# A change to a kernel

A Trainium2 kernel in raw Bass. Each change is traced through the code before it is run; then its result is given, and at the end why.

## The inputs

The reference program's inputs, by name, type and shape:

~~~text
x: float32 [8, 112, 512]
ctx_1024: float32 [8, 375, 256]
L0_attn_wq: float32 [512, 512]
L0_attn_wk: float32 [512, 512]
L0_attn_wv: float32 [512, 512]
L0_attn_wo: float32 [512, 512]
L0_xattn_Wq: float32 [512, 2048]
L0_xattn_Wk: float32 [256, 2048]
L0_xattn_Wv: float32 [256, 2048]
L0_xattn_Wo: float32 [2048, 512]
L0_xattn_gq: float32 [128]
L0_xattn_gk: float32 [128]
L0_ffn_gate_w: float32 [8, 512]
L0_ffn_gate_bias: float32 [8]
L0_ffn_shared_gw: float32 [1408, 512]
L0_ffn_shared_dw: float32 [512, 704]
L0_ffn_up_w: float32 [8, 704, 512]
L0_ffn_down_w: float32 [8, 512, 352]
~~~

## The kernel

This version passes the check below. Parts that the changes do not touch are left out, as marked.

~~~python
from contextlib import ExitStack
import concourse.bass as bass
from concourse import mybir
F32 = mybir.dt.float32
F32R = mybir.dt.float32r
U32 = mybir.dt.uint32
ALU = mybir.AluOpType
ACT = mybir.ActivationFunctionType
AX_X = mybir.AxisListType.X
P = 128
BANK = 512
B, T, D = 8, 112, 512
TOK = B * T
DC = D // P
HALF = B // 2
HT = HALF * T
# ... lines 17 to 19 left out
SA_HEADS, SA_DH, WINDOW = 16, 32, 64
QUAD = P // SA_DH
QUADS = SA_HEADS // QUAD
SA_SCALE = float(SA_DH) ** -0.5
XA_HEADS, XA_DH = 16, 128
KV, CD = 375, 256
CC = CD // P
KT_N = 3
KT = KV // KT_N
KVP = KV + 1
PAIRS = XA_HEADS // 2
PW = 2 * XA_DH
# ... lines 32 to 34 left out
HID_TILES = [(0, P), (P, P), (2 * P, HID - 2 * P)]
HC = len(HID_TILES)
UPS = 2 * HC
TILES = TOK // P
UNIT_W = DC * 2 * HID + HC * D
CHUNK = 2 * HID
SLOT_TILES = 2 * TOK // P + EXPERTS - 1
HPAD = HC * P
def hold(eng, sem, i, per, n):
    if isinstance(i, int) and i * per + n <= 0:
        return
    eng.wait_ge(sem, i * per + n)
# ... lines 47 to 56 stand in the diff
    if len(raw.shape) == 3:
        zeros = zeros.unsqueeze(2)
    return pool.tensor_tensor(hi, raw, zeros.broadcast_to(list(raw.shape)), ALU.add)
def three_products(pe, out, st_hi, st_lo, mv_hi, mv_lo, first, last):
    pe.matmul(out, st_hi, mv_hi, start=first, stop=False)
    pe.matmul(out, st_lo, mv_hi, start=False, stop=False)
    return pe.matmul(out, st_hi, mv_lo, start=False, stop=last)
def layer_norm_stages(env, sem, x, rows, tiles, groups=1):
    st, mv, rstd, half = env["ln_stats"], env["ln_mv"], env["ln_rstd"], env["neg_half"]
    ends = [tiles * (g + 1) // groups for g in range(groups)]
# ... lines 67 to 70 left out
    def power(pool):
        start = 0
        for g, end in enumerate(ends):
# ... lines 74 to 79 left out
    def apply(dve):
        for t in range(tiles):
            dve.wait_ge(sem["ln_pow"], 1 + sum(t >= end for end in ends))
            dve.tensor_scalar(x[0:rows, t, :], x[0:rows, t, :], mv[0:rows, t, 0:1], rstd[0:rows, t:t + 1],
                              ALU.subtract, ALU.mult).then_inc(sem["ln_done"], 1)
    return stat, power, apply
def turn_stages(nc, env, sem, norm_done, banks):
    resid, hi, lo, ident = env["resid"], env["xT_hi"], env["xT_lo"], env["ident"]
# ... lines 88 to 95 left out
    def high(act, b):
        act.wait_ge(sem["turned"], b + 1)
        act.copy(hi[:, :, b * T:(b + 1) * T], views[b % 2]).then_inc(sem["turn_hi"], 1)
    def low(dve, b):
        dve.wait_ge(sem["turn_hi"], b + 1)
        dve.tensor_tensor(lo[:, :, b * T:(b + 1) * T], views[b % 2], hi[:, :, b * T:(b + 1) * T].bitcast(F32),
                          ALU.subtract).then_inc(sem["turn_lo"], 1)
    return turn, high, low
LN_SEMS = ["ln_stat", "ln_mean", "ln_eps", "ln_pow", "ln_done"]
TURN_SEMS = ["turned", "turn_hi", "turn_lo"]
def self_attention(nc, env, xT, x, ctxT, wvT, w_quads):
    LAG, HEAD = 4, 5
# ... lines 108 to 111 left out
    with ExitStack() as es:
        def sb(name, shape, dt=F32):
            return es.enter_context(nc.sbuf_tensor("sa_" + name, shape, dt))
        def ps(name, shape):
            return es.enter_context(nc.psum_tensor("sa_" + name, shape, F32))
# ... lines 117 to 127 left out
        probsT = sb("probsT", [P, 2, QUAD * T])
# ... lines 129 to 132 left out
        scores_ps = ps("scores_ps", [P, QUAD, BANK])
# ... lines 134 to 142 left out
        sem = {n: es.enter_context(nc.semaphore("sa_" + n)) for n in names}
        block = es.enter_context(nc.Block())
        def split_qk_hi(pool, i, q):
            hold(pool, sem["qk_loaded"], i, 16, 16 * (q + 1))
            hold(pool, sem["proj_ready"], i, 4, 4 * q)
            round_high(pool, w_hi[:, 0:2, :], w_raw[:, 0:2, :], env["zero"]).then_inc(sem["qk_hi_done"], 1)
        def split_wo_hi(pool, i, q):
            hold(pool, sem["wo_loaded"], i, 16, 16 * (q + 1))
            hold(pool, sem["y_ready"], i, B, B * q)
            round_high(pool, w_hi[:, 2, :], w_raw[:, 2, :], env["zero"]).then_inc(sem["wo_hi_done"], 1)
# ... lines 153 to 158 left out
        def _(sp):
            for c in range(DC):
                sp.dma_start(wv_raw[:, c, :], wvT[:, c, :]).then_inc(sem[f"wv_{c}_loaded"], 16)
                sp.dma_start(xT_raw[:, c, :], xT[:, c, :]).then_inc(sem[f"xT_{c}_loaded"], 16)
# ... lines 163 to 174 left out
        def _(pool):
            pool.memset(ident[:], 0.0).then_inc(sem["consts_set"], 1)
            pool.memset(mask[:], 0.0).then_inc(sem["consts_set"], 1)
            pool.memset(env["neg_half"][:], -0.5).then_inc(sem["consts_set"], 1)
            pool.memset(env["ones"][:], 1.0).then_inc(sem["consts_set"], 1)
            pool.memset(env["zero"][:], 0.0).then_inc(sem["consts_set"], 1)
# ... lines 181 to 187 left out
            for half in range(2):
                cols = slice(half * (B // 2) * KV, (half + 1) * (B // 2) * KV)
                pool.wait_ge(sem["ctx_loaded"], 16 * (half + 1))
                round_high(pool, ctx_hi[:, :, cols], ctx_raw[:], env["zero"]).then_inc(sem["ctx_hi_done"], 1)
                pool.wait_ge(sem["ctx_hi_done"], half + 1)
                pool.tensor_tensor(ctx_lo[:, :, cols], ctx_raw[:], ctx_hi[:, :, cols].bitcast(F32),
                                   ALU.subtract).then_inc(sem["ctx_lo_done"], 1)
# ... lines 195 to 201 left out
        def _(act):
            for c in range(DC):
                act.wait_ge(sem[f"wv_{c}_loaded"], 16)
                act.copy(wv_hi[:, c, :], wv_raw[:, c, :]).then_inc(sem["wv_hi_done"], 1)
                act.wait_ge(sem[f"xT_{c}_loaded"], 16)
                act.copy(xT_hi[:, c, :], xT_raw[:, c, :]).then_inc(sem["xT_hi_done"], 1)
            for b in range(B):
                act.wait_ge(sem["v_ready"], b + 1)
                act.copy(V[0:T, b, :], scores_ps[0:T, b % QUAD, :]).then_inc(sem["v_copied"], 1)
            def proj_out(i, p):
# ... lines 212 to 214 left out
                act.copy(dst[:, g * HT:(g + 1) * HT], proj_ps[:, 0:HT]).then_inc(sem["proj_copied"], 1)
            proj_out(0, 0)
            proj_out(0, 1)
            def slot(s, i):
                u = s - 4
                if u >= 0:
                    hold(act, sem["oT_ready"], i, B, u + 1)
                    hold(act, sem["y_ready"], i, B, u - 1)
                    act.copy(oT_hi[:, u % 2, :], o_ps[:, 0:T]).then_inc(sem["oT_hi_done"], 1)
                u = s - 2
                if 0 <= u < N:
                    hold(act, sem["probsT_ready"], i, B, u + 1)
                    hold(act, sem["o_ready"], i, B, u - 1)
                    act.copy(probsT[0:T, u % 2, :], probsT_ps[0:T, 0:QUAD * T]).then_inc(sem["probsT_copied"], 1)
# ... lines 229 to 232 left out
                if u < N:
                    hold(act, sem["negmax_ready"], i, B, u + 1)
                    hold(act, sem["probsT_ready"], i, B, u - 3)
# ... lines 236 to 241 left out
        def _(dve):
            for c in range(DC):
                dve.wait_ge(sem["wv_hi_done"], c + 1)
                dve.tensor_tensor(wv_lo[:, c, :], wv_raw[:, c, :], wv_hi[:, c, :].bitcast(F32),
                                  ALU.subtract).then_inc(sem["wv_lo_done"], 1)
                dve.wait_ge(sem["xT_hi_done"], c + 1)
                dve.tensor_tensor(xT_lo[:, c, :], xT_raw[:, c, :], xT_hi[:, c, :].bitcast(F32),
                                  ALU.subtract).then_inc(sem["xT_lo_done"], 1)
            def split_qk_lo(i, q):
                hold(dve, sem["qk_hi_done"], i, 1, q + 1)
                dve.tensor_tensor(w_lo[:, 0:2, :], w_raw[:, 0:2, :], w_hi[:, 0:2, :].bitcast(F32),
                                  ALU.subtract).then_inc(sem["qk_lo_done"], 1)
            def split_wo_lo(i, q):
                hold(dve, sem["wo_hi_done"], i, 1, q + 1)
                dve.tensor_tensor(w_lo[:, 2, :], w_raw[:, 2, :], w_hi[:, 2, :].bitcast(F32),
                                  ALU.subtract).then_inc(sem["wo_lo_done"], 1)
# ... lines 258 to 261 left out
            def slot(s, i):
                u = s - 4
                if u >= 0:
                    hold(dve, sem["oT_hi_done"], i, B, u + 1)
                    dve.tensor_tensor(oT_lo[:, u % 2, :], o_ps[:, 0:T], oT_hi[:, u % 2, :].bitcast(F32),
                                      ALU.subtract).then_inc(sem["oT_lo_done"], 1)
# ... lines 268 to 287 left out
                if 0 <= u < N:
                    hold(dve, sem["o_ready"], i, B, u + 1)
# ... lines 290 to 296 left out
                if u >= 0:
                    hold(dve, sem["y_ready"], i, B, u + 1)
                    hold(dve, sem["y_added"], i, B, u)
                    dve.tensor_tensor(resid[0:T, u % B, :], resid[0:T, u % B, :], y_ps[0:T, :],
                                      ALU.add).then_inc(sem["y_added"], 1)
                    if u == N - B + 1:
                        ln_stat(dve, 0)
                    if u > N - B:
                        dve.wait_ge(sem["y_added"], u + 1)
# ... lines 306 to 308 left out
        def _(pe):
            for start in range(0, B, QUAD):
                for c in range(DC):
                    pe.wait_ge(sem["wv_lo_done"], c + 1)
                    pe.wait_ge(sem["xT_lo_done"], c + 1)
                    for b in range(start, start + QUAD):
                        if start and c == 0:
                            pe.wait_ge(sem["v_copied"], b - QUAD + 1)
                        cols = slice(b * T, (b + 1) * T)
# ... lines 318 to 335 left out
            def slot(s, i):
# ... lines 337 to 341 left out
                if u < N:
                    hold(pe, sem["proj_copied"], i, 4, 4 * (u // B) + 2 * (u % B // HALF) + 2)
                    hold(pe, sem["masked_done"], i, B, u)
                    cols = slice(u % B * T, (u % B + 1) * T)
                    for r in range(QUAD):
                        rows = slice(r * SA_DH, (r + 1) * SA_DH)
                        mm = pe.matmul(scores_ps[0:T, r, 0:T], qT[rows, cols], kT[rows, cols], start=True, stop=True)
                    mm.then_inc(sem["scores_ready"], 1)
                u = s - 2
                if 0 <= u < N:
# ... lines 352 to 355 left out
                    mm.then_inc(sem["probsT_ready"], 1)
# ... lines 357 to 360 left out
                if 0 <= u < N:
                    hold(pe, sem["probsT_copied"], i, B, u + 1)
                    hold(pe, sem["oT_lo_done"], i, B, u)
                    for r in range(QUAD):
                        head = (i + u // B) * P + r * SA_DH
                        mm = pe.matmul(o_ps[0:T, r * SA_DH:(r + 1) * SA_DH], probsT[0:T, u % 2, r * T:(r + 1) * T],
                                       V[0:T, u % B, bass.ds(head, SA_DH)], start=True, stop=True)
                    mm.then_inc(sem["o_ready"], 1)
                u = s - 4
                if u >= 0:
                    hold(pe, sem["wo_lo_done"], i, 1, u // B + 1)
                    hold(pe, sem["oT_lo_done"], i, B, u + 1)
                    hold(pe, sem["y_added"], i, B, u)
                    three_products(pe, y_ps[0:T, :], oT_hi[:, u % 2, :], oT_lo[:, u % 2, :], w_hi[:, 2, :], w_lo[:, 2, :],
# ... lines 375 to 382 stand in the diff
    ln_power, ln_apply = layer_norm_stages(env, env["self_norm"], resid, T, B)[1:]
    next_stat = layer_norm_stages(env, env["cross_norm"], resid, T, B)[0]
    with ExitStack() as es:
        def sb(name, shape, dt=F32):
            return es.enter_context(nc.sbuf_tensor("xa_" + name, shape, dt))
        def ps(name, shape):
            return es.enter_context(nc.psum_tensor("xa_" + name, shape, F32))
# ... lines 390 to 395 left out
        gain_in, gain = sb("gain_in", [P, 2]), sb("gain", [P, 1])
        qT_hi, qT_lo = sb("qT_hi", [P, 2, TOK], F32R), sb("qT_lo", [P, 2, TOK], F32R)
        q_sq = sb("q_sq", [P, 2, HT])
        q_ms, q_scale = sb("q_ms", [P, 2, 2, HALF]), sb("q_scale", [P, 2, 2, HALF])
        k_sq, k_hat = sb("k_sq", [P, KT_N * PW]), sb("k_hat", [P, KT_N * PW])
# ... lines 401 to 409 stand in the diff
        row_sum, inv_sum = sb("row_sum", [P, 2, 2]), sb("inv_sum", [P, 2, 2])
        k01_ps = ps("k01_ps", [P, BANK])
        k2_ps = ps("k2_ps", [P, BANK])
        c_ps = ps("c_ps", [P, BANK])
        turn_ps = ps("turn_ps", [P, 2, BANK])
        scores_ps = ps("scores_ps", [P, 2, BANK])
        y_ps = ps("y_ps", [P, BANK])
        names = """wq_loaded wk_loaded wv_loaded wo_loaded gains_loaded gain_ready pads_set
            wq_hi_done wq_lo_done wk_hi_done wk_lo_done wv_hi_done wv_lo_done wo_hi_done wo_lo_done
# ... lines 419 to 426 stand in the diff
        def split_hi(pool, i, q, name, raw, hi, done, per, count):
            hold(pool, sem[name + "_loaded"], i, 16, 16 * (q + 1))
            hold(pool, sem[done], i, per, count)
            round_high(pool, hi[:], raw[:], env["zero"]).then_inc(sem[name + "_hi_done"], 1)
        def split_lo(dve, i, q, name, raw, hi, lo):
            hold(dve, sem[name + "_hi_done"], i, 1, q + 1)
            dve.tensor_tensor(lo[:], raw[:], hi[:].bitcast(F32), ALU.subtract).then_inc(sem[name + "_lo_done"], 1)
        def proj_after(s):
            p = {1: 2, 3: 3, 5: 4, 7: 5}.get(s % B)
            if p is None or 4 * (s // B) + p >= 4 * PAIRS:
                return None
            return 4 * (s // B) + p
        def squares_after(s):
            k = {0: 0, 4: 1}.get(s % B)
            if s == 0 or k is None or 2 * (s // B) + k >= 2 * PAIRS:
# ... lines 442 to 447 left out
        c_view = c_ps[:, 0:CC * 2 * T].rearrange("p (c h t) -> p c h t", c=CC, h=2)
        o_view = y_ps[:, 0:4 * T].rearrange("p (h t) -> p h t", h=2)
        @block.sync
        def _(sp):
            loads = ((wk_raw, "wk", slice(4 * PW, 6 * PW)), (wv_raw, "wv", slice(6 * PW, 8 * PW)),
                     (wq_raw, "wq", slice(0, 4 * PW)), (wo_raw, "wo", slice(8 * PW, 12 * PW)))
            for raw, name, cols in loads:
# ... lines 455 to 472 stand in the diff
                load_weights(i + 1, "wv")
                load_nat(3, i, 3)
                load_weights(i + 1, "wo")
                for u in range(4, B + 2):
                    load_nat(u % B, i, u)
            for u in range(N - B + 2, N):
                load_nat(u % B, 0, u)
        @block.gpsimd
        def _(pool):
            pool.memset(kT_hi[:, :, KV:KVP].bitcast(F32), 0.0).then_inc(sem["pads_set"], 1)
            pool.memset(kT_lo[:, :, KV:KVP].bitcast(F32), 0.0).then_inc(sem["pads_set"], 1)
            pool.memset(sum_eps[:], XA_DH * RMS_EPS).then_inc(sem["pads_set"], 1)
            ln_power(pool)
            split_hi(pool, 0, 0, "wk", wk_raw, wk_hi, "k_ready", B, 0)
            split_hi(pool, 0, 0, "wq", wq_raw, wq_hi, "q_ready", 4, 0)
# ... lines 488 to 490 left out
            def query_scale(i, k):
# ... lines 492 to 494 left out
                pool.tensor_tensor(q_scale[0:T, g], q_ms[0:T, g], env["neg_half"][0:T, 0:2 * HALF].rearrange(
                    "p (a b) -> p a b", a=2), ALU.pow).then_inc(sem["q_scale_done"], 1)
            def slot(s, i):
                if s % B == 5 and s // B + 1 < PAIRS:
                    q = s // B + 1
                    split_hi(pool, i, q, "wq", wq_raw, wq_hi, "q_ready", 4, 4 * q)
                    split_lo(pool, i, q, "wq", wq_raw, wq_hi, wq_lo)
                if s % B == 3 and s // B < PAIRS:
                    split_hi(pool, i, s // B, "wv", wv_raw, wv_hi, "o_ready", HALF, HALF * (s // B))
                if s % B == 4 and s // B < PAIRS:
                    split_hi(pool, i, s // B, "wo", wo_raw, wo_hi, "y_ready", B, B * (s // B))
                u = s
                if u < N:
                    hold(pool, sem["kss_done"], i, B, u + 1)
                    pool.tensor_tensor(k_ms[0:KT, :], k_ss[0:KT, :], sum_eps[0:KT, :], ALU.add).then_inc(sem["kms_done"], 1)
                    hold(pool, sem["kms_done"], i, B, u + 1)
                    hold(pool, sem["khat_done"], i, 2 * B, 2 * u)
                    pool.tensor_tensor(k_inv[0:KT, :], k_ms[0:KT, :], env["neg_half"][0:KT, 0:2 * KT_N],
                                       ALU.pow).then_inc(sem["kinv_done"], 1)
                if s % B == 7 and s // B + 1 < PAIRS:
# ... lines 515 to 520 stand in the diff
                                       inv_sum[0:T, u % 2, :].unsqueeze(2).broadcast_to([T, 2, KV]),
                                       ALU.mult).then_inc(sem["probs_done"], 1)
                k = squares_after(s)
                if k is not None:
                    query_scale(i, k)
                if s == 0:
                    query_scale(0, 0)
            run_slots(pool, slot, HEAD, LAG, PAIRS)
        @block.scalar
        def _(act):
            def queries_out(i, p):
                g, h = p // 2 % 2, p % 2
                hold(act, sem["q_ready"], i, 4, p + 1)
                act.activation(qT_hi[:, h, g * HT:(g + 1) * HT], y_ps[:, 0:HT], ACT.Copy,
# ... lines 535 to 538 left out
            def slot(s, i):
                u = s - 3
                if 0 <= u < N:
                    hold(act, sem["c_ready"], i, B, u + 1)
                    if u % 2 == 0:
                        hold(act, sem["o_ready"], i, HALF, u // 2)
                    act.copy(cT_hi[:, :, :, u % 2 * T:(u % 2 + 1) * T], c_view).then_inc(sem["cT_hi_done"], 1)
                u = s
                if u < N:
                    hold(act, sem["k_ready"], i, 2 * B, 2 * u + 1)
                    hold(act, sem["kss_done"], i, B, u)
                    act.activation(k_sq[0:KT, 0:2 * PW], k01_ps[0:KT, :], ACT.Square).then_inc(sem["k_sq_done"], 1)
                u = s - 1
                if 0 <= u < N:
                    hold(act, sem["kT_ready"], i, B, u + 1)
                    act.copy(kT_hi[:, :, 0:KV], turn_ps[:, :, 0:KV]).then_inc(sem["kT_hi_done"], 1)
                u = s
# ... lines 556 to 566 stand in the diff
                    hold(act, sem["probsT_ready"], i, B, u - 1)
                    for h in range(2):
                        act.activation(probs[0:T, u % 2, h, :], scores_ps[0:T, h, 0:KV], ACT.Exp,
                                       bias=bias[0:T, u % 2, h:h + 1],
                                       scale=q_scale[0:T, u % B // HALF, h, u % HALF:u % HALF + 1],
                                       accum_out=row_sum[0:T, u % 2, h:h + 1]).then_inc(sem["exp_done"], 1)
                j = joined_in(s)
                if j is not None:
                    hold(act, sem["o_ready"], i, HALF, j + 1)
                    hold(act, sem["y_ready"], i, B, 2 * j)
                    act.copy(oT_hi[:], o_view).then_inc(sem["oT_hi_done"], 1)
# ... lines 578 to 586 left out
            run_slots(act, slot, HEAD, LAG, PAIRS)
        @block.vector
        def _(dve):
            ln_apply(dve)
            split_lo(dve, 0, 0, "wk", wk_raw, wk_hi, wk_lo)
            def queries_out(i, p):
                g, h = p // 2 % 2, p % 2
                cols = slice(g * HT, (g + 1) * HT)
                hold(dve, sem["q_sq_done"], i, 4, p + 1)
                dve.scalar_tensor_tensor(out=qT_lo[:, h, cols], in0=y_ps[:, 0:HT], scalar=gain[:, 0:1],
                                         in1=qT_hi[:, h, cols].bitcast(F32), op0=ALU.mult,
                                         op1=ALU.subtract).then_inc(sem["q_lo_done"], 1)
            def mean_squares(i, k):
                hold(dve, sem["qss_ready"], i, 2, k + 1)
                hold(dve, sem["q_scale_done"], i, 2, k - 1)
                dve.tensor_scalar(q_ms[0:T, k % 2].rearrange("p a b -> p (a b)"), y_ps[0:T, 0:2 * HALF], XA_DH * RMS_EPS,
                                  None, ALU.add).then_inc(sem["qms_done"], 1)
            def slot(s, i):
                u = s - 3
                if 0 <= u < N:
                    hold(dve, sem["cT_hi_done"], i, B, u + 1)
                    part = slice(u % 2 * T, (u % 2 + 1) * T)
                    dve.tensor_tensor(cT_lo[:, :, :, part], c_view, cT_hi[:, :, :, part].bitcast(F32),
                                      ALU.subtract).then_inc(sem["cT_lo_done"], 1)
                u = s - 1
                if 0 <= u < N:
                    hold(dve, sem["kT_hi_done"], i, B, u + 1)
                    dve.tensor_tensor(kT_lo[:, :, 0:KV], turn_ps[:, :, 0:KV], kT_hi[:, :, 0:KV].bitcast(F32),
                                      ALU.subtract).then_inc(sem["kT_lo_done"], 1)
                u = s - 5
                if 0 <= u < N:
                    hold(dve, sem["y_ready"], i, B, u + 1)
                    hold(dve, sem["y_added"], i, B, u)
                    dve.tensor_tensor(resid[0:T, u % B, :], resid[0:T, u % B, :], y_ps[0:T, :],
                                      ALU.add).then_inc(sem["y_added"], 1)
                    if u >= N - B:
                        dve.wait_ge(sem["y_added"], u + 1)
                        next_stat(dve, u % B)
                u = s
                if u < N:
                    hold(dve, sem["k_sq_done"], i, 2 * B, 2 * u + 2)
                    hold(dve, sem["kms_done"], i, B, u)
                    dve.tensor_reduce(k_ss[0:KT, :], k_sq[0:KT, :].rearrange("p (a d) -> p a d", d=XA_DH), AX_X,
                                      ALU.add).then_inc(sem["kss_done"], 1)
                u = s - 1
                if 0 <= u < N:
                    hold(dve, sem["scores_ready"], i, B, u + 1)
                    hold(dve, sem["bias_ready"], i, B, u)
                    dve.tensor_reduce(row_max[0:T, u % 2, :], scores_ps[0:T, :, 0:KV], AX_X, ALU.max).then_inc(sem["max_done"], 1)
                    hold(dve, sem["max_done"], i, B, u + 1)
                    hold(dve, sem["q_scale_done"], i, 2, 2 * (u // B) + u % B // HALF + 1)
                    hold(dve, sem["exp_done"], i, 2 * B, 2 * (u - 1))
                    dve.scalar_tensor_tensor(out=bias[0:T, u % 2, :], in0=row_max[0:T, u % 2, :], scalar=-1.0,
                                             in1=q_scale[0:T, u % B // HALF, :, u % HALF], op0=ALU.mult,
# ... lines 641 to 649 stand in the diff
                    hold(dve, sem["kT_ready"], i, B, u)
                    dve.tensor_tensor(k_hat[0:KT, 0:2 * PW].rearrange("p (a d) -> p a d", d=XA_DH),
                                      k01_ps[0:KT, :].rearrange("p (a d) -> p a d", d=XA_DH),
                                      k_inv[0:KT, 0:4].unsqueeze(2).broadcast_to([KT, 4, XA_DH]),
                                      ALU.mult).then_inc(sem["khat_done"], 1)
                    dve.tensor_tensor(k_hat[0:KT, 2 * PW:3 * PW].rearrange("p (a d) -> p a d", d=XA_DH),
                                      k2_ps[0:KT, 0:PW].rearrange("p (a d) -> p a d", d=XA_DH),
                                      k_inv[0:KT, 4:6].unsqueeze(2).broadcast_to([KT, 2, XA_DH]),
# ... lines 658 to 663 left out
                if s % B == 3 and s // B < PAIRS:
                    split_lo(dve, i, s // B, "wv", wv_raw, wv_hi, wv_lo)
                if s % B == 4 and s // B < PAIRS:
                    split_lo(dve, i, s // B, "wo", wo_raw, wo_hi, wo_lo)
                if s % B == 7 and s // B + 1 < PAIRS:
                    split_lo(dve, i, s // B + 1, "wk", wk_raw, wk_hi, wk_lo)
                j = joined_in(s)
                if j is not None:
                    hold(dve, sem["oT_hi_done"], i, HALF, j + 1)
                    dve.tensor_tensor(oT_lo[:], o_view, oT_hi[:].bitcast(F32), ALU.subtract).then_inc(sem["oT_lo_done"], 1)
# ... lines 674 to 679 left out
                if s == 0:
                    for b in range(B):
                        turn_low(dve, b)
                    split_lo(dve, 0, 0, "wq", wq_raw, wq_hi, wq_lo)
# ... lines 684 to 687 left out
            run_slots(dve, slot, HEAD, LAG, PAIRS)
        @block.tensor
        def _(pe):
            def project(out, u, tile, w_hi, w_lo):
                cols = slice(u % B * KV + tile * KT, u % B * KV + (tile + 1) * KT)
                for c in range(CC):
                    mm = three_products(pe, out, ctx_hi[:, c, cols], ctx_lo[:, c, cols], w_hi[:, c, :], w_lo[:, c, :],
                                        c == 0, c == CC - 1)
                return mm
            def queries(i, p):
# ... lines 698 to 700 left out
                for c in range(DC):
                    w = slice(h * XA_DH, (h + 1) * XA_DH)
                    mm = three_products(pe, y_ps[:, 0:HT], wq_hi[:, c, w], wq_lo[:, c, w],
# ... lines 704 to 706 left out
            def sum_squares(i, k):
                hold(pe, sem["q_sq_done"], i, 4, 2 * k + 2)
                hold(pe, sem["q_lo_done"], i, 4, 2 * k + 2)
                for h in range(2):
                    for b in range(HALF):
                        at = h * HALF + b
                        mm = pe.matmul(y_ps[0:T, at:at + 1], q_sq[:, h, b * T:(b + 1) * T], env["ones"][:, 0:1],
# ... lines 714 to 729 stand in the diff
                hold(pe, sem["cT_lo_done"], i, B, 2 * j + 2)
                hold(pe, sem["y_added"], i, B, s - 4)
                for h in range(2):
                    w = slice(h * XA_DH, (h + 1) * XA_DH)
                    for c in range(CC):
                        mm = three_products(pe, o_view[:, h], wv_hi[:, c, w], wv_lo[:, c, w], cT_hi[:, c, h], cT_lo[:, c, h],
                                            c == 0, c == CC - 1)
                mm.then_inc(sem["o_ready"], 1)
            def slot(s, i):
                u = s
                if u < N:
                    hold(pe, sem["wk_lo_done"], i, 1, u // B + 1)
                    hold(pe, sem["khat_done"], i, 2 * B, 2 * u)
                    project(k01_ps[0:KT, 0:PW], u, 0, wk_hi, wk_lo)
                    project(k01_ps[0:KT, PW:2 * PW], u, 1, wk_hi, wk_lo).then_inc(sem["k_ready"], 1)
# ... lines 745 to 752 stand in the diff
                            mm = pe.transpose(turn_ps[:, h, t * KT:(t + 1) * KT], k_hat[0:KT, at:at + XA_DH], ident[0:KT, 0:KT])
                    mm.then_inc(sem["kT_ready"], 1)
                u = s - 5
                if 0 <= u < N:
                    hold(pe, sem["wo_lo_done"], i, 1, u // B + 1)
                    hold(pe, sem["oT_lo_done"], i, HALF, u // 2 + 1)
                    read_out(s, i)
                    part = slice(u % 2 * T, (u % 2 + 1) * T)
                    for h in range(2):
                        mm = three_products(pe, y_ps[0:T, :], oT_hi[:, h, part], oT_lo[:, h, part], wo_hi[:, h, :],
                                            wo_lo[:, h, :], h == 0, h == 1)
                    mm.then_inc(sem["y_ready"], 1)
                u = s
                if u < N:
# ... lines 767 to 779 stand in the diff
                    hold(pe, sem["probs_done"], i, B, u + 1)
# ... lines 781 to 788 stand in the diff
                                              ident[0:T, 0:T])
                    mm.then_inc(sem["probsT_ready"], 1)
                p, k, j = proj_after(s), squares_after(s), joined_in(s)
                if p is not None:
                    hold(pe, sem["y_added"], i, B, s - 4)
# ... lines 794 to 799 left out
                if k is not None:
                    hold(pe, sem["y_added"], i, B, s - 4)
                    if j is not None:
                        hold(pe, sem["oT_lo_done"], i, HALF, j + 1)
# ... lines 804 to 811 left out
            def read_out(s, i):
                hold(pe, sem["y_added"], i, B, s - 5)
# ... lines 814 to 819 left out
            run_slots(pe, slot, HEAD, LAG, PAIRS)
def experts(nc, env, gateT, gate_bias, w_units, sorted_x, sorted_y, out):
    resid, xT_hi, xT_lo, ident = env["resid"], env["xT_hi"], env["xT_lo"], env["ident"]
# ... lines 823 to 826 left out
    with ExitStack() as es:
        def sb(name, shape, dt=F32):
            return es.enter_context(nc.sbuf_tensor("ex_" + name, shape, dt))
        def ps(name, shape):
            return es.enter_context(nc.psum_tensor("ex_" + name, shape, F32))
# ... lines 832 to 845 left out
        before, every = sb("before", [P, P]), sb("every", [P, P])
# ... lines 847 to 859 left out
        turn_ps = ps("turn_ps", [P, 2, BANK])
# ... lines 861 to 867 left out
        sem = {n: es.enter_context(nc.semaphore("ex_" + n)) for n in names + LN_SEMS + TURN_SEMS}
        ln_power, ln_apply = layer_norm_stages(env, env["cross_norm"], resid, T, B)[1:]
        out_stat, out_power, out_apply = layer_norm_stages(env, sem, rows, P, TILES, groups=2)
        turn, turn_high, turn_low = turn_stages(nc, env, sem, env["cross_norm"]["ln_done"], [turn_ps[:, 0], turn_ps[:, 1]])
# ... lines 872 to 881 left out
        def _(sp):
            def load(u, unit):
# ... lines 884 to 888 left out
                sp.dma_start(raw[:, u % RING, UP], w_units[unit, :, UP]).then_inc(sem[f"up_{u % RING}_loaded"], 16)
                if u == RING:
                    sp.wait_ge(sem["down_lo_done"], 1)
                if u > RING:
                    sp.wait_ge(sem["y_ready"], downs_before(u - RING + 1))
                sp.dma_start(raw[:, u % RING, DOWN], w_units[unit, :, DOWN]).then_inc(sem[f"down_{u % RING}_loaded"], 16)
# ... lines 895 to 897 left out
            for a, z in pieces:
                sp.wait_ge(env["cross_norm"]["ln_done"], a // T + 1)
# ... lines 900 to 908 left out
            def load_x(j):
                if j >= 2:
                    sp.wait_ge(sem["xb_turned"], j - 1)
                sp.dma_start(x_nat[:, j % 2, :], sorted_x[j * P:(j + 1) * P, :]).then_inc(sem[f"x_{j % 2}_loaded"], 16)
            def store_y(j):
                sp.wait_ge(sem["y_taken"], TILES + j + 1)
                sp.dma_start(sorted_y[j * P:(j + 1) * P, :], y_sb[:, j % 2, :]).then_inc(sem[f"y_{j % 2}_stored"], 16)
# ... lines 916 to 936 left out
        def _(pool):
# ... lines 938 to 941 left out
            round_high(pool, gate_hi[:], gate_w[:], env["zero"]).then_inc(sem["gate_hi_done"], 1)
            pool.wait_ge(sem["gate_hi_done"], 1)
            pool.tensor_tensor(gate_lo[:], gate_w[:], gate_hi[:].bitcast(F32), ALU.subtract).then_inc(sem["gate_lo_done"], 1)
            def up_low(unit, u):
                for c in (2, 3):
                    pool.wait_ge(sem["up_hi_done"], DC * unit + c + 1)
                    pool.tensor_tensor(up_lo[:, c, :], raw[:, u % RING, c * CHUNK:(c + 1) * CHUNK], up_hi[:, c, :].bitcast(F32),
                                       ALU.subtract).then_inc(sem["up_lo_g"], 1)
# ... lines 950 to 964 left out
            def split_h(unit, k):
# ... lines 966 to 968 left out
                cols = slice(g * HT, (g + 1) * HT)
                pool.wait_ge(sem["mul_done"], k + 1 if unit == 0 else UPS + NB + k + 1)
                if unit == 1 and k == 0:
                    pool.wait_ge(sem["y_ready"], TILES)
                round_high(pool, h_hi[0:m, c, cols], h_full[0:m, k % 2, :], env["zero"]).then_inc(sem["h_hi_done"], 1)
                pool.wait_ge(sem["h_hi_done"], n + 1)
                pool.tensor_tensor(h_lo[0:m, c, cols], h_full[0:m, k % 2, :], h_hi[0:m, c, cols].bitcast(F32),
                                   ALU.subtract).then_inc(sem["h_lo_done"], 1)
            def scatter(k):
                for t in range(TILES):
                    at = k * TILES + t
# ... lines 980 to 994 left out
            def gather(n):
                t, k = divmod(n, 2)
                at = k * TILES + t
                if n >= B:
                    pool.wait_ge(sem["combined"], n - B + 1)
                pool.indirect_dma_start(resid[:, n % B, :], None, sorted_y,
                                        bass.IndirectOffsetOnAxis(ap=slots[:, at:at + 1], axis=0)).then_inc(sem[f"got_{n % B}"], 16)
# ... lines 1002 to 1010 left out
        def _(act):
            def up_high(unit, u):
                act.wait_ge(sem[f"up_{u % RING}_loaded"], 16 * (u // RING + 1))
                if unit == 1:
                    act.wait_ge(sem["up_ready"], UPS)
                for c in range(DC):
                    act.copy(up_hi[:, c, :], raw[:, u % RING, c * CHUNK:(c + 1) * CHUNK]).then_inc(sem["up_hi_done"], 1)
            def down_high(unit, u):
                act.wait_ge(sem[f"down_{u % RING}_loaded"], 16 * (u // RING + 1))
                if unit == 1:
                    act.wait_ge(sem["y_ready"], TILES)
                act.copy(down_hi[:], raw[:, u % RING, DOWN]).then_inc(sem["down_hi_done"], 1)
# ... lines 1023 to 1028 left out
            def block_x(j):
                act.wait_ge(sem["xb_turned"], j + 1)
                act.copy(xb[:], turn_ps[:, 0, :]).then_inc(sem["xb_done"], 1)
# ... lines 1032 to 1035 left out
            for g in range(2):
                act.wait_ge(sem["logitsT_ready"], g + 1)
                act.copy(logitsT[:, g * HT:(g + 1) * HT], turn_ps[0:E, g, 0:HT]).then_inc(sem["logitsT_copied"], 1)
# ... lines 1039 to 1044 left out
            for j in range(NB):
# ... lines 1046 to 1051 left out
                act.copy(hT[:], turn_ps[:, 1, 0:HPAD]).then_inc(sem["hT_done"], 1)
# ... lines 1053 to 1059 left out
        def _(dve):
# ... lines 1061 to 1063 left out
            def up_low(unit, u, c):
                dve.wait_ge(sem["up_hi_done"], DC * unit + c + 1)
                dve.tensor_tensor(up_lo[:, c, :], raw[:, u % RING, c * CHUNK:(c + 1) * CHUNK], up_hi[:, c, :].bitcast(F32),
                                  ALU.subtract).then_inc(sem["up_lo_v"], 1)
            def down_low(unit, u):
                dve.wait_ge(sem["down_hi_done"], unit + 1)
                dve.tensor_tensor(down_lo[:], raw[:, u % RING, DOWN], down_hi[:].bitcast(F32),
                                  ALU.subtract).then_inc(sem["down_lo_done"], 1)
# ... lines 1072 to 1131 left out
            def add_shared(t, base):
                n = base + t
                dve.wait_ge(sem["y_ready"], n + 1)
# ... lines 1135 to 1140 left out
            def take(j):
                n = TILES + j
                dve.wait_ge(sem["y_ready"], n + 1)
                if j == 0:
                    dve.wait_ge(sem["cleared"], 16)
                if j >= 2:
                    dve.wait_ge(sem[f"y_{j % 2}_stored"], 16 * (j // 2))
# ... lines 1148 to 1197 left out
        def _(pe):
# ... lines 1199 to 1201 left out
            def logits_T():
                pe.wait_ge(sem["gate_lo_done"], 1)
                for g in range(2):
                    cols = slice(g * HT, (g + 1) * HT)
# ... lines 1206 to 1225 left out
            def dense_up(k, base):
                g, c = divmod(k, HC)
                at, m = HID_TILES[c]
# ... lines 1229 to 1231 left out
                cols = slice(g * HT, (g + 1) * HT)
# ... lines 1233 to 1238 left out
            def dense_down(unit, t, base):
# ... lines 1240 to 1247 left out
                cols = slice(t * P, (t + 1) * P)
# ... lines 1249 to 1252 left out
                mm.then_inc(sem["y_ready"], 1)
            def turn_block(j):
                pe.wait_ge(sem[f"x_{j % 2}_loaded"], 16 * (j // 2 + 1))
# ... lines 1256 to 1260 left out
            def block_up(j):
# ... lines 1262 to 1264 left out
                pe.wait_ge(sem[f"up_{u % RING}_loaded"], 16 * (u // RING + 1))
# ... lines 1266 to 1278 left out
            def block_down(j):
                u, n = j + 1, TILES + j
                pe.wait_ge(sem["hT_done"], j + 1)
                pe.wait_ge(sem[f"down_{u % RING}_loaded"], 16 * (u // RING + 1))
                pe.wait_ge(sem["y_taken"], n - 1)
                for c in range(HC):
                    w = slice(DC * CHUNK + c * D, DC * CHUNK + (c + 1) * D)
                    mm = pe.matmul(y_ps[:, n % 2, :], hT[:, c * P:(c + 1) * P], raw[:, u % RING, w],
                                   start=(c == 0), stop=(c == HC - 1))
                mm.then_inc(sem["y_ready"], 1)
# ... lines 1289 to 1312 left out
            block_down(NB - 1)
            for k in range(1, UPS):
                dense_up(k, UPS + NB)
            for t in range(TILES):
                dense_down(1, t, TILES + NB)
# ... lines 1318 to 1323 stand in the diff
        env = {
            "resid": sb("resid", [P, B, D]),
            "xT_hi": sb("xT_hi", [P, DC, TOK], F32R),
            "xT_lo": sb("xT_lo", [P, DC, TOK], F32R),
            "ident": sb("ident", [P, P]),
# ... lines 1329 to 1333 left out
            "ln_rstd": sb("ln_rstd", [P, B]),
        }
        for norm in ("self_norm", "cross_norm"):
            env[norm] = {n: es.enter_context(nc.semaphore(f"{norm}_{n}")) for n in LN_SEMS}
        with ExitStack() as ctx_es:
# ... lines 1339 to 1345 stand in the diff
    import concourse.bacc as bacc
    from concourse.bass_utils import run_bass_kernel_spmd
    a = {k: np.asarray(v) for k, v in inputs.items()}
    def chunks(w):
        return w.reshape(w.shape[0] // P, P, w.shape[1]).transpose(1, 0, 2)
# ... lines 1351 to 1353 left out
    for q in range(QUADS):
        rows = slice(q * P, (q + 1) * P)
# ... lines 1356 to 1358 left out
    for q in range(PAIRS):
        cols = slice(q * PW, (q + 1) * PW)
        pairs.append(np.concatenate([chunks(a["L0_xattn_Wq"][:, cols]).reshape(P, -1),
                                     chunks(a["L0_xattn_Wk"][:, cols]).reshape(P, -1),
                                     chunks(a["L0_xattn_Wv"][:, cols]).reshape(P, -1),
                                     chunks(a["L0_xattn_Wo"][cols]).reshape(P, -1)], axis=1))
# ... lines 1365 to 1369 left out
    for s in range(SHARED // HID):
        rows = slice(s * HID, (s + 1) * HID)
        gu = np.concatenate([shared_gw[SHARED:][rows], shared_gw[:SHARED][rows]], axis=0)
        units.append(unit(gu.T, shared_dw.T[rows]))
    arrays = {
        "xT": chunks(x.reshape(TOK, D).T),
        "x_rows": x.transpose(1, 0, 2),
        "ctxT": chunks(ctx.reshape(B * KV, CD).T),
        "ctx_nat": ctx.reshape(B // 2, 2, KT_N, KT, CD).transpose(0, 3, 1, 2, 4).reshape(B // 2, KT, 2, KT_N * CD),
# ... lines 1379 to 1393 left out
~~~

## The check

Each version is built for the chip and then run in the instruction-level simulator with its race detector on. The run must end, and the outputs must be finite and agree with the reference within bounds. A version can fail by a data race, a semaphore race, a deadlock, NaN or inf, wrong values, a read of memory that it has not written, or a refusal by the build. The simulator fills memory that was never written with NaN and refuses most reads of bytes that still belong to an earlier tile. The race detector takes semaphore waits and drains, with what follows from them, as order. Queue order serves between TensorE's matmuls and transposes, except in the row-tile case below; on another engine it does not order a compute instruction's write after an earlier compute instruction's read, whatever the distance. It also counts as data races, when nothing orders them, two engines on one PSUM bank and 32-partition quadrant, reads included; two matmuls from different row tiles of one tiling mode into one bank and quadrant; and two Pool instructions in which different Q7 cores both read or both write the same 16 partitions, the cores being counted from each operand's start partition. A wait on an engine's compute instruction covers its earlier compute instructions. Most reads of SBUF or PSUM bytes last written under another tensor's name are refused, padding included.

## Change 1, to the kernel above

~~~diff
--- before.py
+++ after.py
@@ -47,10 +47,11 @@
 def run_slots(eng, slot, head, lag, groups):
     for s in range(head):
         slot(s, 0)
-    with eng.Fori(0, groups - 1) as i:
+    loops = groups - 1 - head // B
+    with eng.Fori(0, loops) as i:
         for s in range(head, head + B):
             slot(s, i)
-    for s in range(head + B * (groups - 1), lag + B * groups):
+    for s in range(head + B * loops, lag + B * groups):
         slot(s, 0)
 def round_high(pool, hi, raw, zero):
     zeros = zero[0:raw.shape[0], 0:1]
@@ -375,8 +376,8 @@
                                    True, True).then_inc(sem["y_ready"], 1)
             run_slots(pe, slot, HEAD, LAG, QUADS)
     return sorted(handle.num for handle in sem.values())
-def cross_attention(nc, env, w_pairs, gains, ctx_nat, ended):
-    LAG, HEAD = 5, 5
+def cross_attention(nc, env, w_pairs, gains, ctx_nat, ctx_split, ended):
+    LAG, HEAD = 5, B + 5
     N = PAIRS * B
     resid, xT_hi, xT_lo, ident = env["resid"], env["xT_hi"], env["xT_lo"], env["ident"]
     ctx_hi, ctx_lo = env["ctx_hi"], env["ctx_lo"]
@@ -401,9 +402,10 @@
         k_ss, k_ms, k_inv = sb("k_ss", [P, 2 * KT_N]), sb("k_ms", [P, 2 * KT_N]), sb("k_inv", [P, 2 * KT_N])
         sum_eps = sb("sum_eps", [P, 2 * KT_N])
         kT_hi, kT_lo = sb("kT_hi", [P, 2, KVP], F32R), sb("kT_lo", [P, 2, KVP], F32R)
-        nat = sb("nat", [P, 2, KT_N * CD])
+        nat = sb("nat", [P, 2, 2, KT_N * CD], F32R)
+        nat_raw = sb("nat_raw", [P, 2, KT_N * CD])
         probs = sb("probs", [P, 2, 2, KV])
-        probsT = sb("probsT", [P, 2, 2, KT_N * T])
+        probsT_hi, probsT_lo = sb("probsT_hi", [P, 2, KT_N * T], F32R), sb("probsT_lo", [P, 2, KT_N * T], F32R)
         cT_hi, cT_lo = sb("cT_hi", [P, CC, 2, 2 * T], F32R), sb("cT_lo", [P, CC, 2, 2 * T], F32R)
         oT_hi, oT_lo = sb("oT_hi", [P, 2, 2 * T], F32R), sb("oT_lo", [P, 2, 2 * T], F32R)
         row_max, bias = sb("row_max", [P, 2, 2]), sb("bias", [P, 2, 2])
@@ -419,8 +421,8 @@
             q_ready q_hi_done q_sq_done q_lo_done qss_ready qms_done q_scale_done
             k_ready k_sq_done kss_done kms_done kinv_done khat_done
             kT_ready kT_hi_done kT_lo_done scores_ready max_done bias_ready exp_done inv_done probs_done
-            probsT_ready probsT_0_done probsT_1_done c_ready cT_hi_done cT_lo_done o_ready oT_hi_done oT_lo_done
-            y_ready y_added nat_0_loaded nat_1_loaded""".split()
+            probsT_ready probsT_hi_done probsT_lo_done c_ready cT_hi_done cT_lo_done o_ready oT_hi_done oT_lo_done
+            y_ready y_added nat_raw_loaded nat_hi_done nat_lo_done nat_stored nat_0_loaded nat_1_loaded""".split()
         sem = {n: es.enter_context(nc.semaphore("xa_" + n)) for n in names + TURN_SEMS}
         turn, turn_high, turn_low = turn_stages(nc, env, sem, env["self_norm"]["ln_done"], [scores_ps[:, 0], scores_ps[:, 1]])
         block = es.enter_context(nc.Block())
@@ -455,18 +457,37 @@
                 sp.dma_start(raw[:].rearrange("p a n -> p (a n)"), w_pairs[0, :, cols]).then_inc(sem[name + "_loaded"], 16)
                 if name == "wq":
                     sp.dma_start(gain_in[:], gains).then_inc(sem["gains_loaded"], 16)
+            def load_raw(u):
+                if u >= 2:
+                    sp.wait_ge(sem["nat_lo_done"], u - 1)
+                sp.dma_start(nat_raw[0:KT, u % 2], ctx_nat[u // 2, :, u % 2, :]).then_inc(sem["nat_raw_loaded"], 16)
+            def store_nat(u):
+                sp.wait_ge(sem["nat_lo_done"], u + 1)
+                sp.dma_start(ctx_split[u // 2, :, :, u % 2, :], nat[0:KT, u % 2].bitcast(F32)).then_inc(sem["nat_stored"], 16)
             def load_nat(b, i, u):
-                if u >= 2:
-                    hold(sp, sem["c_ready"], i, B, u - 1)
-                sp.dma_start(nat[0:KT, b % 2], ctx_nat[b // 2, :, b % 2, :]).then_inc(sem[f"nat_{b % 2}_loaded"], 16)
+                hold(sp, sem["c_ready"], i, B, u - 1)
+                sp.dma_start(nat[0:KT, b % 2].bitcast(F32), ctx_split[b // 2, :, :, b % 2, :]).then_inc(sem[f"nat_{b % 2}_loaded"], 16)
             def load_weights(q, name):
                 raw, cols = {name: (raw, cols) for raw, name, cols in loads}[name]
                 sp.wait_ge(sem[name + "_lo_done"], q)
                 sp.dma_start(raw[:].rearrange("p a n -> p (a n)"), w_pairs[q, :, cols]).then_inc(sem[name + "_loaded"], 16)
-            load_nat(0, 0, 0)
-            load_nat(1, 0, 1)
+            load_raw(0)
+            load_raw(1)
             sp.sem_clear(range(ended[0], ended[-1] + 1))
-            with sp.Fori(0, PAIRS - 1) as i:
+            load_weights(1, "wq")
+            load_weights(1, "wk")
+            for u in range(B):
+                store_nat(u)
+                if u + 2 < B:
+                    load_raw(u + 2)
+                if u == 2:
+                    load_weights(1, "wv")
+                if u == 3:
+                    load_weights(1, "wo")
+            sp.wait_ge(sem["nat_stored"], 16 * B)
+            load_nat(0, 0, B)
+            load_nat(1, 0, B + 1)
+            with sp.Fori(1, PAIRS - 1) as i:
                 load_weights(i + 1, "wq")
                 load_weights(i + 1, "wk")
                 load_nat(2, i, 2)
@@ -515,6 +536,10 @@
                     q = s // B + 1
                     split_hi(pool, i, q, "wk", wk_raw, wk_hi, "k_ready", 2 * B, 2 * B * q)
                 u = s - 1
+                if 0 <= u < B:
+                    pool.wait_ge(sem["nat_hi_done"], u + 1)
+                    pool.tensor_tensor(nat[0:KT, u % 2, 1], nat_raw[0:KT, u % 2], nat[0:KT, u % 2, 0].bitcast(F32),
+                                       ALU.subtract).then_inc(sem["nat_lo_done"], 1)
                 if 0 <= u < N:
                     hold(pool, sem["inv_done"], i, B, u + 1)
                     pool.tensor_tensor(probs[0:T, u % 2], probs[0:T, u % 2],
@@ -556,11 +581,18 @@
                 if u < N:
                     hold(act, sem["k_ready"], i, 2 * B, 2 * u + 2)
                     act.activation(k_sq[0:KT, 2 * PW:3 * PW], k2_ps[0:KT, 0:PW], ACT.Square).then_inc(sem["k_sq_done"], 1)
+                u = s - 1
+                if 0 <= u < B:
+                    act.wait_ge(sem["nat_raw_loaded"], 16 * (u + 1))
+                    if u >= 2:
+                        act.wait_ge(sem["c_ready"], u - 1)
+                        act.wait_ge(sem["nat_stored"], 16 * (u - 1))
+                    act.copy(nat[0:KT, u % 2, 0], nat_raw[0:KT, u % 2]).then_inc(sem["nat_hi_done"], 1)
                 u = s - 2
                 if 0 <= u < N:
                     hold(act, sem["probsT_ready"], i, B, u + 1)
-                    hold(act, sem["c_ready"], i, B, u - 1)
-                    act.copy(probsT[0:KT, u % 2, 0], turn_ps[0:KT, 0, 0:KT_N * T]).then_inc(sem["probsT_0_done"], 1)
+                    hold(act, sem["c_ready"], i, B, u)
+                    act.copy(probsT_hi[0:KT], turn_ps[0:KT, :, 0:KT_N * T]).then_inc(sem["probsT_hi_done"], 1)
                 u = s - 1
                 if 0 <= u < N:
                     hold(act, sem["bias_ready"], i, B, u + 1)
@@ -641,9 +673,9 @@
                                              op1=ALU.mult).then_inc(sem["bias_ready"], 1)
                 u = s - 2
                 if 0 <= u < N:
-                    hold(dve, sem["probsT_ready"], i, B, u + 1)
-                    hold(dve, sem["c_ready"], i, B, u - 1)
-                    dve.tensor_copy(probsT[0:KT, u % 2, 1], turn_ps[0:KT, 1, 0:KT_N * T]).then_inc(sem["probsT_1_done"], 1)
+                    hold(dve, sem["probsT_hi_done"], i, B, u + 1)
+                    dve.tensor_tensor(probsT_lo[0:KT], turn_ps[0:KT, :, 0:KT_N * T], probsT_hi[0:KT].bitcast(F32),
+                                      ALU.subtract).then_inc(sem["probsT_lo_done"], 1)
                 u = s
                 if u < N:
                     hold(dve, sem["kinv_done"], i, B, u + 1)
@@ -714,16 +746,22 @@
                                        start=True, stop=True)
                 mm.then_inc(sem["qss_ready"], 1)
             def context_of(u, i):
-                hold(pe, sem["probsT_0_done"], i, B, u + 1)
-                hold(pe, sem["probsT_1_done"], i, B, u + 1)
-                hold(pe, sem[f"nat_{u % 2}_loaded"], i, 16 * HALF, 16 * (u // 2 + 1))
+                if u < B:
+                    pe.wait_ge(sem["nat_lo_done"], u + 1)
+                else:
+                    hold(pe, sem[f"nat_{u % 2}_loaded"], i, 16 * HALF, 16 * (u // 2 - HALF + 1))
                 hold(pe, sem["cT_lo_done"], i, B, u)
+                hold(pe, sem["probsT_hi_done"], i, B, u + 1)
                 for c in range(CC):
-                    for t in range(KT_N):
-                        at = slice(t * CD + c * P, t * CD + (c + 1) * P)
-                        cols = slice(t * T, (t + 1) * T)
-                        mm = pe.matmul(c_view[:, c], nat[0:KT, u % 2, at], probsT[0:KT, u % 2, :, cols],
-                                       start=(t == 0), stop=(t == KT_N - 1))
+                    tiles = [(slice(t * CD + c * P, t * CD + (c + 1) * P), slice(t * T, (t + 1) * T)) for t in range(KT_N)]
+                    for t, (at, cols) in enumerate(tiles):
+                        pe.matmul(c_view[:, c], nat[0:KT, u % 2, 0, at], probsT_hi[0:KT, :, cols], start=(t == 0), stop=False)
+                        pe.matmul(c_view[:, c], nat[0:KT, u % 2, 1, at], probsT_hi[0:KT, :, cols], start=False, stop=False)
+                    if c == 0:
+                        hold(pe, sem["probsT_lo_done"], i, B, u + 1)
+                    for t, (at, cols) in enumerate(tiles):
+                        mm = pe.matmul(c_view[:, c], nat[0:KT, u % 2, 0, at], probsT_lo[0:KT, :, cols],
+                                       start=False, stop=(t == KT_N - 1))
                 mm.then_inc(sem["c_ready"], 1)
             def join(s, i, j):
                 hold(pe, sem["wv_lo_done"], i, 1, j // HALF + 1)
@@ -745,8 +783,7 @@
                 u = s - 1
                 if 0 <= u < N:
                     hold(pe, sem["khat_done"], i, 2 * B, 2 * u + 2)
-                    hold(pe, sem["probsT_0_done"], i, B, u - 1)
-                    hold(pe, sem["probsT_1_done"], i, B, u - 1)
+                    hold(pe, sem["probsT_lo_done"], i, B, u - 1)
                     for h in range(2):
                         for t in range(KT_N):
                             at = (2 * t + h) * XA_DH
@@ -767,13 +804,16 @@
                     project(k2_ps[0:KT, 0:PW], u, 2, wk_hi, wk_lo).then_inc(sem["k_ready"], 1)
                 u = s - 1
                 if 0 <= u < N:
-                    hold(pe, sem["kT_lo_done"], i, B, u + 1)
+                    hold(pe, sem["kT_hi_done"], i, B, u + 1)
                     hold(pe, sem["q_lo_done"], i, 4, 4 * (u // B) + 2 * (u % B // HALF) + 2)
                     hold(pe, sem["exp_done"], i, 2 * B, 2 * u)
                     cols = slice(u % B * T, (u % B + 1) * T)
                     for h in range(2):
-                        mm = three_products(pe, scores_ps[0:T, h, 0:KVP], qT_hi[:, h, cols], qT_lo[:, h, cols],
-                                            kT_hi[:, h, :], kT_lo[:, h, :], True, True)
+                        pe.matmul(scores_ps[0:T, h, 0:KVP], qT_hi[:, h, cols], kT_hi[:, h, :], start=True, stop=False)
+                        pe.matmul(scores_ps[0:T, h, 0:KVP], qT_lo[:, h, cols], kT_hi[:, h, :], start=False, stop=False)
+                    hold(pe, sem["kT_lo_done"], i, B, u + 1)
+                    for h in range(2):
+                        mm = pe.matmul(scores_ps[0:T, h, 0:KVP], qT_hi[:, h, cols], kT_lo[:, h, :], start=False, stop=True)
                     mm.then_inc(sem["scores_ready"], 1)
                 u = s - 2
                 if 0 <= u < N:
@@ -781,8 +821,7 @@
                     if s - 1 < N:
                         hold(pe, sem["kT_lo_done"], i, B, u + 2)
                     else:
-                        hold(pe, sem["probsT_0_done"], i, B, u)
-                        hold(pe, sem["probsT_1_done"], i, B, u)
+                        hold(pe, sem["probsT_lo_done"], i, B, u)
                     for h in range(2):
                         for t in range(KT_N):
                             mm = pe.transpose(turn_ps[0:KT, h, t * T:(t + 1) * T], probs[0:T, u % 2, h, t * KT:(t + 1) * KT],
@@ -1318,6 +1357,7 @@
 def decoder_layer(nc, xT, x, ctxT, ctx_nat, wvT, w_quads, w_pairs, gains, gateT, gate_bias, w_units, out):
     sorted_x = nc.dram_tensor("sorted_x", (SLOT_TILES * P, D), F32, kind="Internal").ap()
     sorted_y = nc.dram_tensor("sorted_y", (SLOT_TILES * P, D), F32, kind="Internal").ap()
+    ctx_split = nc.dram_tensor("ctx_split", (B // 2, KT, 2, 2, KT_N * CD), F32, kind="Internal").ap()
     with ExitStack() as es:
         def sb(name, shape, dt=F32):
             return es.enter_context(nc.sbuf_tensor(name, shape, dt))
@@ -1339,7 +1379,7 @@
             for name in ("ctx_hi", "ctx_lo"):
                 env[name] = ctx_es.enter_context(nc.sbuf_tensor(name, [P, CC, B * KV], F32R))
             ended = self_attention(nc, env, xT, x, ctxT, wvT, w_quads)
-            cross_attention(nc, env, w_pairs, gains, ctx_nat, ended)
+            cross_attention(nc, env, w_pairs, gains, ctx_nat, ctx_split, ended)
         experts(nc, env, gateT, gate_bias, w_units, sorted_x, sorted_y, out)
 def kernel(**inputs):
     import numpy as np
~~~

### Trace

1. The hunks in order.
 - `run_slots`: loop count becomes `groups - 1 - head // B`, and the tail start follows it.
 - Cross attention: `HEAD = B + 5`, new argument `ctx_split`.
 - Buffers: `nat` becomes [P,2,2,768] F32R, `nat_raw` [P,2,768] is new, `probsT` becomes single-buffered `probsT_hi`/`probsT_lo`.
 - Semaphores: `probsT_hi_done`, `probsT_lo_done`, `nat_raw_loaded`, `nat_hi_done`, `nat_lo_done`, `nat_stored`.
 - Sync: `load_raw`, `store_nat`, reworked `load_nat`, loop from 1.
 - Pool: writes `nat[..., 1]` for u<8. Scalar: writes `nat[..., 0]` for u<8 and `probsT_hi`. Vector: `probsT_lo`.
 - Tensor: `context_of` with three products, changed waits on `turn_ps`, scores split in two phases.
 - DRAM: `ctx_split` (4,125,2,2,768), passed on.

2. Loop counts. Self attention has head 5, so `head // B` is 0, the loop has 3 trips and the tail starts at 29, as before. Cross attention has head 13, loops = 8-1-1 = 6. Head slots are 0..12, loop slots 13..60, tail 61..68. Every slot occurs once. In the loop s is 13..20, so u = s-1 is at least 12, and the `u < B` branches are traced only in the head. The wq split at s=13 gives q = 2 + i, up to 7. This closes.

3. Later `nat` loads. Do counts match? Two come before the loop (u=8,9). Trips i=1..6 issue local u=2..9, which are real 10..57. The tail issues 58..63. That is 56 loads, 28 of each parity. `context_of(63)` waits for 16*(31-4+1)=448=16*28. `context_of(8)` waits for 16. Slot reuse: u=8 waits `c_ready` >= 7, so context 6 has been read; u=10 waits for 8+1=9. Before u=8, `sp.wait_ge(sem["nat_stored"], 16 * B)` demands all eight stores, so both the DRAM data and the old `nat` reads are finished. Each parity has its own semaphore, and its next load waits for the context that consumed the previous one. This closes.

4. Raw loads. Slot 0 and slot 1 are filled by
 `load_raw(0)` / `load_raw(1)`, back to back, with no wait between them, since `if u >= 2` guards the only wait. Both do `.then_inc(sem["nat_raw_loaded"], 16)`. The first reader is scalar slot 1: `act.wait_ge(sem["nat_raw_loaded"], 16 * (u + 1))` with u=0, hence 16, followed by a read of `nat_raw[0:KT, 0]`.
 Must the 16 come from load 0? The Trainium skill (DMA: Bandwidth & Descriptors) says that a DMA's increments come from engines that finish independently, that two DMAs in flight on one semaphore can fill each other's counts, and that one queue does not order completions. The operand has 125 partitions on its slowest dimension on both sides, so k is the largest divisor of 125 up to 16, namely 5. Under HWDGE, 11 increments of each transfer are posted at once. Two transfers can thus bring 22 before any data has landed. The wait for 16 does not prove that load 0 finished.

5. Does another wait order load 0 before that read? Between the loads and the read, sync does `sem_clear` on the self-attention range, then `load_weights(1, "wq")`, which waits for weight splitting and says nothing about raw data. On scalar, the waits of slot 1 before `act.copy(nat[0:KT, 0, 0], nat_raw[0:KT, 0])` are on `k_ready`, `kss_done` and `kT_ready`, products of the projections. None follows from `nat_raw_loaded`. The suspicion stands: different increments can meet the wait at 16. At the same time the slot 0 bytes are not ordered before the read.

6. Middle trips for the same semaphore. `load_raw(2)` waits `nat_lo_done` >= 1, which itself descends from the ambiguous wait at 16. Load 1 can still be in flight then, and scalar waits for 32 with u=1. Loads 1 and 2 both can contribute. The pattern continues through u=7, whose wait at 128 requires all eight loads and is exact.

7. `nat_stored`. `store_nat(0)` waits `nat_lo_done` >= 1 and `store_nat(1)` waits >= 2. Nothing waits for store 0 between them. Scalar for u=2 waits for 16 before overwriting slot 0, while store 1 may be in flight. The same ambiguity exists here, with an overwrite of bytes that store 0 may still be reading. The final wait for 128 is exact.

8. Is there a hang earlier? Sync: weights wq/wk(1) need `wq_lo_done`, `wk_lo_done` >= 1, given at start and in slot 0 on vector. `load_raw(4)` is issued before the wv wait, and wv's low split is in slot 3. Scalar slot 5 (u=4) needs raw 80 and stored 48, both issued by then. The wo wait needs slot 4, reached without raw 6. Scalar's `c_ready` >= u-1 for u=2 is already demanded by the cT copy in slot 3. No cycle appears; lines 794-799, where `context_of` is called, are left out.

9. `probsT` single buffer. Scalar waits `c_ready` >= u, so context u-1 has read both halves. Vector waits `probsT_hi_done` >= u+1, which carries that order and also keeps the two engines' reads of the `turn_ps` banks apart. K transposes for u=s-1 wait `probsT_lo_done` >= u-1, covering probability tile u-2. The probability transposes wait `kT_lo_done` >= u+2. In the drain, the other branch waits lo >= u. These close.

10. Accumulation. In `context_of`, c=0 ends with its lo products before c=1 issues `start=True`, so a bit clear in `c_ps` cannot spoil an open group. The scores groups for h=0 and h=1 overlap, but `scores_ps` [P,2,BANK] puts them in separate banks; the skill's PSUM page limits a clear to one bank. Only the lo products need `kT_lo_done`, which is waited for before they issue.

11. Operands. Both `nat` and `probsT_*` are F32R, written by copy or subtract into F32R outputs. The moving operand is 2*112=224 columns and `c_view` takes 448 of 512. The Pool subtract touches SBUF only. DRAM slice [125,2,768] matches `nat[0:KT, u % 2]`.

12. Space. `nat` grows by 6144 and `nat_raw` adds 6144; `probsT` stays at 5376. The printed large tensors plus weight buffers inferred from their loads come to about 200560 of about 212,800 bytes, with small tensors left out. No overflow is shown.

13. Weighing. Loop counts, slot reuse and PSUM order hold. The fault met first is the wait at 16 on `nat_raw_loaded` in scalar slot 1, with two loads unordered on that semaphore; `nat_stored` repeats it later. The missing order is present on every schedule, whether or not the bytes come out right. The forecast is a semaphore race report at that wait; the data race on `nat_raw` is its consequence.

Verdict before the run: it fails with a semaphore race (chance of passing: 8 in 100).

### Result

The version failed with a semaphore race.

~~~text
SemaphoreRace: Activation (I-2208) waits for semaphore $200 xa_nat_raw_loaded >= 16, which can be met by SP (I-1741) (incremented it to 16) and also by SP (I-1742) (incremented it to 32): on hardware the wait may pass after either.
~~~

## Trying a fix

Step 4 found it: I-1741 and I-1742 are likely `load_raw(0)` and `load_raw(1)`; $200 reaches 16 or 32 while Activation I-2208 waits for 16. Each slot needs its own semaphore, for `nat_stored` (step 7) too; idle `nat_0_loaded` and `nat_1_loaded` can count raw loads.

~~~diff
--- before.py
+++ after.py
@@ -423,5 +423,5 @@
             kT_ready kT_hi_done kT_lo_done scores_ready max_done bias_ready exp_done inv_done probs_done
             probsT_ready probsT_hi_done probsT_lo_done c_ready cT_hi_done cT_lo_done o_ready oT_hi_done oT_lo_done
-            y_ready y_added nat_raw_loaded nat_hi_done nat_lo_done nat_stored nat_0_loaded nat_1_loaded""".split()
+            y_ready y_added nat_hi_done nat_lo_done nat_0_stored nat_1_stored nat_0_loaded nat_1_loaded""".split()
         sem = {n: es.enter_context(nc.semaphore("xa_" + n)) for n in names + TURN_SEMS}
         turn, turn_high, turn_low = turn_stages(nc, env, sem, env["self_norm"]["ln_done"], [scores_ps[:, 0], scores_ps[:, 1]])
@@ -461,8 +461,8 @@
                 if u >= 2:
                     sp.wait_ge(sem["nat_lo_done"], u - 1)
-                sp.dma_start(nat_raw[0:KT, u % 2], ctx_nat[u // 2, :, u % 2, :]).then_inc(sem["nat_raw_loaded"], 16)
+                sp.dma_start(nat_raw[0:KT, u % 2], ctx_nat[u // 2, :, u % 2, :]).then_inc(sem[f"nat_{u % 2}_loaded"], 16)
             def store_nat(u):
                 sp.wait_ge(sem["nat_lo_done"], u + 1)
-                sp.dma_start(ctx_split[u // 2, :, :, u % 2, :], nat[0:KT, u % 2].bitcast(F32)).then_inc(sem["nat_stored"], 16)
+                sp.dma_start(ctx_split[u // 2, :, :, u % 2, :], nat[0:KT, u % 2].bitcast(F32)).then_inc(sem[f"nat_{u % 2}_stored"], 16)
             def load_nat(b, i, u):
                 hold(sp, sem["c_ready"], i, B, u - 1)
@@ -485,5 +485,6 @@
                 if u == 3:
                     load_weights(1, "wo")
-            sp.wait_ge(sem["nat_stored"], 16 * B)
+            sp.wait_ge(sem["nat_0_stored"], 16 * HALF)
+            sp.wait_ge(sem["nat_1_stored"], 16 * HALF)
             load_nat(0, 0, B)
             load_nat(1, 0, B + 1)
@@ -584,8 +585,8 @@
                 u = s - 1
                 if 0 <= u < B:
-                    act.wait_ge(sem["nat_raw_loaded"], 16 * (u + 1))
+                    act.wait_ge(sem[f"nat_{u % 2}_loaded"], 16 * (u // 2 + 1))
                     if u >= 2:
                         act.wait_ge(sem["c_ready"], u - 1)
-                        act.wait_ge(sem["nat_stored"], 16 * (u - 1))
+                        act.wait_ge(sem[f"nat_{u % 2}_stored"], 16 * (u // 2))
                     act.copy(nat[0:KT, u % 2, 0], nat_raw[0:KT, u % 2]).then_inc(sem["nat_hi_done"], 1)
                 u = s - 2
@@ -750,5 +751,5 @@
                     pe.wait_ge(sem["nat_lo_done"], u + 1)
                 else:
-                    hold(pe, sem[f"nat_{u % 2}_loaded"], i, 16 * HALF, 16 * (u // 2 - HALF + 1))
+                    hold(pe, sem[f"nat_{u % 2}_loaded"], i, 16 * HALF, 16 * (u // 2 + 1))
                 hold(pe, sem["cT_lo_done"], i, B, u)
                 hold(pe, sem["probsT_hi_done"], i, B, u + 1)
~~~

On each parity, the next raw load follows `nat_lo_done`, hence the scalar wait, and the next store follows the scalar copy that waited for the previous one. Four raw loads bring 64, so tensor waits run from 80 at u=8 to 512 at u=63, matching 32 loads per parity. The semaphore total stays unchanged. The remaining risk is a fault hidden by the early stop, such as one in left-out lines. Chance of passing: 82 in 100.

The patched version passed the check.

The run confirms the patch in the simulator; the patched version was not run on a chip. It cures the fault: each wait on a raw load or a store now has one transfer that can meet it. The split of `nat_stored` goes with it, though no run tested that hunk alone. The patch gives up no part of the change, and the two transfers of a pair may still overlap. The call of `context_of`, in lines 794 to 799, is not printed, so the patched thresholds there are read from its definition alone.

## Why change 1 failed

The deciding rule is that two DMAs in flight on one semaphore fill each other's counts, and that one queue does not order their completion; it is in the Trainium skill's DMA page. Only `load_raw` increments `nat_raw_loaded`, so the counts 16 and 32 in the message are those of `load_raw(0)` and `load_raw(1)`.

Before the change, `load_nat(0, 0, 0)` and `load_nat(1, 0, 1)` counted on a semaphore per parity.

The result on a chip could be wrong, because the copy may take stale bytes. This was not run; the same page reports stale partitions when two DMAs in flight share one semaphore.

The trace in hindsight. The forecast before the run was right. Step 4 decided it, and step 5 showed that no printed scalar wait orders load 0.

Step 6 is loose: "The pattern continues through u=7". The ambiguous waits end at u=6 (112, with loads 6 and 7 possibly both in flight); the wait of 128 at u=7 needs all eight loads, as the same sentence says.

Step 7's second fault is real in the printed code: `nat_stored` >= 16 with stores 0 and 1 open. The message does not name it; the patched version splits it by parity.

The pass settles the doubts on loop counts, deadlock and PSUM in the simulator. Step 12's 200560 bytes rests on inferred buffers, and step 8 on an unprinted `context_of` call.

Step 11 says that `nat` is written by copy or subtract into F32R outputs. That holds only for the first eight tiles: from u=8 on, `load_nat` fills `nat` by DMA through `.bitcast(F32)`, with the halves that `store_nat` put in `ctx_split`. This did not decide the result.

To carry over. When several DMAs count on one semaphore and a wait counts only some of them, check that every other one is ordered after that wait, or after the completion of those that the wait counts. If one is not, give the transfers in flight their own semaphores, add the missing order, or wait for all of them, and recount the thresholds.
